# Gated cross-attention block with top-two mixture-of-experts feed-forward

A Trainium2 kernel in raw Bass, and a series of changes to it. Each change is traced through the code, then its result is given.

The first part runs over eight batches as a software pipeline in which each full `Iteration` works on the tail of one batch, the attention of the current one and the preparation of the next. TensorE issues score and value matmuls over 52 steps and slips at most one small `fill` per step into the PSUM tensor `spare`, handed over by `fill_ready` and `fill_taken`. VectorE takes maxima, normalisation statistics and the routing steps, ScalarE the exponentials, GpSimd the value weighting and the scatter of routed rows, and SP the loads and stores. The second part walks over 39 blocks of 256 routed rows, with the expert weights in two slots, and adds the scaled results into `out`. Engines are ordered by semaphores, most of whose targets are running totals over batches or blocks.

## The inputs

The reference program's inputs, by name, type and shape:

~~~text
x: float32 [8, 512, 256]
ctx_1024: float32 [8, 1601, 256]
g_xattn: float32 [1]
g_ffn: float32 [1]
L0_xattn_Wq: float32 [256, 256]
L0_xattn_Wk: float32 [256, 256]
L0_xattn_Wv: float32 [256, 256]
L0_xattn_Wo: float32 [256, 256]
L0_ffn_router_w: float32 [8, 256]
L0_ffn_w1: float32 [8, 256, 1024]
L0_ffn_w2: float32 [8, 1024, 256]
~~~

## The kernel

This version passes the check below. Parts that the changes do not touch are left out, as marked.

~~~python
from contextlib import ExitStack
import concourse.bass as bass
from concourse import mybir
ALU = mybir.AluOpType
ACT = mybir.ActivationFunctionType
AX = mybir.AxisListType
F32 = mybir.dt.float32
BF16 = mybir.dt.bfloat16
I32 = mybir.dt.int32
U32 = mybir.dt.uint32
SP_ENGINE = mybir.EngineType.SP
P = 128
B, N, D = 8, 512, 256
L = 1601
H = 16
DH = D // H
E, HID = 8, 1024
EPS = 1e-5
KC = D // P
NT = N // P
LT = (L + P - 1) // P
GH = 4
G = H // GH
STEPS = G * LT
UNITS = 2 * STEPS
RING = 4
SLOTS = 3
K_PART = (0, 0, 0, 1, 1, 1, 2, 2)
Q_PART = (0, 1, 2, 0, 1, 2, 0, 1)
BLOCKS = len(K_PART)
KCHUNK = 4
KCOLS = [(L * i) // KCHUNK for i in range(KCHUNK + 1)]
KCMAX = max(KCOLS[i + 1] - KCOLS[i] for i in range(KCHUNK))
CHUNKS = KC + KC * KCHUNK
VF = (LT + 1) // 2
TOKENS = B * N
ROW = D + 2
BLK = 256
REGION = TOKENS + BLK
SPARE = E * REGION
NBLK = (2 * TOKENS) // BLK + E - 1
LOADS = 16 * 2 * BLOCKS
FILL_AT = {
# ... lines 44 to 53 left out
class Iteration:
    def __init__(self, b, tail=True, cur=True, nxt=True):
        self.b, self.tail, self.cur, self.next = b, tail, cur, nxt
        has = {"tail": tail, "cur": cur, "next": nxt}
# ... lines 58 to 74 left out
    def made(self, name, i):
        return self.base + self.number[(name, i)] + 1
def over_batches(eng, run):
    run(Iteration(-1, tail=False, cur=False))
    run(Iteration(0, tail=False))
    with eng.Fori(1, B - 1) as b:
        run(Iteration(b))
    run(Iteration(B - 1, nxt=False))
    run(Iteration(B, cur=False, nxt=False))
def wait(eng, sem, value):
    if not (isinstance(value, int) and value <= 0):
        eng.wait_ge(sem, value)
def wait_apart(eng, sem, value, passed):
    eng.wait_ge(sem, value)
    eng.sem_inc(passed, 1)
class Chain:
    def __init__(self, eng, sem, before):
        self.eng, self.sem, self.n, self.any = eng, sem, before, False
# ... lines 93 to 95 left out
    def settle(self):
        if self.any:
            self.eng.wait_ge(self.sem, self.n)
def in_turn(chain, steps):
    chain.settle()
    next(steps, None)
def rows_of(lt):
    return min(P, L - lt * P)
def attention_and_routing(nc, keep, x, ctx_t, g_xattn, g_ffn, wq_t, wk_t, wv_t, wo_t, router_t,
# ... lines 105 to 109 left out
    with ExitStack() as ctx:
        def sb(name, shape, dt=F32):
            return ctx.enter_context(nc.sbuf_tensor(name, shape, dt))
        def sem(name):
            return ctx.enter_context(nc.semaphore(name))
# ... lines 115 to 162 left out
        scores = ctx.enter_context(nc.psum_tensor("scores", [P, 2 * SLOTS, N], F32))
        acc = ctx.enter_context(nc.psum_tensor("acc", [P, N], F32))
        spare = ctx.enter_context(nc.psum_tensor("spare", [P, N], F32))
# ... lines 166 to 194 left out
        rstd2_step = sem("rstd2_step")
        rows_ready = sem("rows_ready")
        logits_max = sem("logits_max")
        route_exp = sem("route_exp")
        route_step = sem("route_step")
        place_step = sem("place_step")
        rows_out = sem("rows_out")
        x2_stored = sem("x2_stored")
        centred1 = sem("centred1")
        centred2 = sem("centred2")
        rows1_ready = sem("rows1_ready")
        passed_sp, passed_dve, passed_pool = (sem(f"passed_{e}") for e in ("sp", "dve", "pool"))
        ROUTE_STEPS, PLACE_STEPS = 25, 6
        DVE_SETUP = 5 + 2 * E
        block = ctx.enter_context(nc.Block())
        N_WEIGHTS = 5
        @block.sync
        def _(sp):
            for g_sb, g_in in ((gx, g_xattn), (gf, g_ffn)):
                sp.dma_start(g_sb[:, :], g_in.partition_broadcast(P)).then_inc(gates_in, 16)
            def run(it):
                b = it.b
                if it.next:
                    if it.cur:
                        wait_apart(sp, fill_taken, it.base, passed_sp)
                    sp.dma_start(x_in[:, :, :], x_rows[b + 1]).then_inc(x_loaded, 16)
                    sp.dma_start(ctx_sb[:, :, :], ctx_rows[b + 1]).then_inc(ctx_loaded, 16)
                    if isinstance(b, int) and b < 0:
                        for w_sb, w in ((wq_sb, wq_t), (wk_sb, wk_t), (wv_sb, wv_t), (wo_sb, wo_t), (router_sb, router_t)):
                            sp.dma_start(w_sb[:, :, :], w.rearrange("(k p) n -> p k n", p=P)).then_inc(weights_in, 16)
                if it.cur:
                    wait(sp, scores_ready, b * UNITS)
                    load_stacks(3)
                if it.tail:
                    sp.dma_start(x2[:, :, :], x_rows[b - 1]).then_inc(x2_loaded, 16)
                    sp.wait_ge(fill_taken, it.made("out_proj", 1))
                    sp.dma_start(out_rows[b - 1], x2[:, :, :]).then_inc(x2_stored, 16)
                if it.next:
                    if it.cur:
                        for g in range(G):
                            sp.wait_ge(stack_in[g], (b + 1) * LOADS)
                    for c in range(CHUNKS):
                        sp.wait_ge(parts_ready, (b + 1) * CHUNKS + c + 1)
                        if c < KC:
                            sp.dma_start(q_parts_dram[:, c * P:(c + 1) * P, :].rearrange("s p n -> p s n"),
                                         parts[:, c % 2, :, :]).then_inc(parts_stored[c % 2], 16)
                        else:
                            m, i = (c - KC) // KCHUNK, (c - KC) % KCHUNK
                            n = KCOLS[i + 1] - KCOLS[i]
                            sp.dma_start(k_parts_dram[:, m * P:(m + 1) * P, KCOLS[i]:KCOLS[i + 1]].rearrange("s p n -> p s n"),
                                         parts[:, c % 2, :, 0:n]).then_inc(parts_stored[c % 2], 16)
                    for half in range(2):
                        wait_apart(sp, parts_stored[half], (b + 2) * (CHUNKS // 2) * 16, passed_sp)
                    for g in range(G - 1):
                        if it.cur:
                            sp.wait_ge(scores_ready, b * UNITS + (g + 1) * 2 * LT)
                        load_stacks(g)
                if it.tail:
                    wait_apart(sp, x2_stored, b * 16, passed_sp)
                    wait_apart(sp, rows_ready, 2 * b, passed_sp)
            def load_stacks(g):
                for blk in range(BLOCKS):
                    rows = slice(blk * DH, (blk + 1) * DH)
                    heads = slice(g * GH * DH, (g + 1) * GH * DH)
                    sp.dma_start(q_stack[rows, g, :, :], q_parts_dram[Q_PART[blk], heads, :].rearrange(
                        "(h c) n -> c h n", c=DH)).then_inc(stack_in[g], 16)
                    sp.dma_start(k_stack[rows, g, :, :], k_parts_dram[K_PART[blk], heads, :].rearrange(
                        "(h c) n -> c h n", c=DH)).then_inc(stack_in[g], 16)
            over_batches(sp, run)
        @block.tensor
        def _(pe):
            pe.wait_ge(constants, 1)
            def fill(it, name, i):
                b = it.b
                wait(pe, fill_taken, it.made(name, i) - 1)
                if name == "x_turn":
                    pe.wait_ge(xn_ready, 2 * (b + 2))
                    for t in range(NT):
                        mm = pe.transpose(spare[:, t * P:(t + 1) * P], x_in[:, t, i * P:(i + 1) * P], ident[:, :])
                elif name == "q":
                    for k in range(KC):
                        mm = pe.matmul(spare[:, :], wq_sb[:, k, i * P:(i + 1) * P], x_t[:, k, :],
                                       start=(k == 0), stop=(k == KC - 1))
                elif name == "k":
                    m, c = i // KCHUNK, i % KCHUNK
                    for k in range(KC):
                        mm = pe.matmul(spare[:, 0:KCOLS[c + 1] - KCOLS[c]], wk_sb[:, k, m * P:(m + 1) * P],
                                       ctx_sb[:, k, KCOLS[c]:KCOLS[c + 1]], start=(k == 0), stop=(k == KC - 1))
                elif name == "v":
                    if i == 0:
                        if isinstance(b, int) and b < 0:
                            pe.wait_ge(weights_in, N_WEIGHTS * 16)
                        pe.wait_ge(ctx_loaded, (b + 2) * 16)
                    for lt in range(2 * i, min(2 * i + 2, LT)):
                        r = rows_of(lt)
                        for k in range(KC):
                            mm = pe.matmul(spare[0:r, (lt % 2) * D:(lt % 2 + 1) * D], ctx_sb[:, k, lt * P:lt * P + r],
                                           wv_sb[:, k, :], start=(k == 0), stop=(k == KC - 1))
                elif name == "o_turn":
                    pe.wait_ge(acc_taken, b * G + i + 1 if i < G - 1 else b * G)
                    for t in range(NT):
                        mm = pe.transpose(spare[:, t * P:(t + 1) * P], o_acc[:, t * P:(t + 1) * P], ident[:, :])
                elif name == "attn_turn":
                    for t in range(NT):
                        mm = pe.transpose(spare[:, t * P:(t + 1) * P], attn[:, t, i * P:(i + 1) * P], ident[:, :])
# ... lines 300 to 313 left out
                else:
                    pe.wait_ge(route_step, b * ROUTE_STEPS)
                    pe.matmul(spare[:, 0:NT * E], tri[:, :], chosen[:, :, :], start=True, stop=False)
                    mm = pe.matmul(spare[:, 0:NT * E], ones[:, :], seen_at[:, :, :], start=False, stop=True)
                mm.then_inc(fill_ready, 1)
            def unit_scores(b, s, p):
                u = 2 * s + p
                g, lt = s // LT, s % LT
                if lt == 0 and p == 0:
                    pe.wait_ge(stack_in[g], (b + 1) * LOADS)
                wait(pe, exp_done, b * UNITS + (u - SLOTS + 1 if u >= SLOTS else (-1, 0, -2)[u]))
                for j in (2 * p, 2 * p + 1):
                    r = rows_of(lt)
# ... lines 327 to 329 left out
            def weigh(b, s):
# ... lines 331 to 333 left out
                if lt == 0:
                    wait(pe, acc_taken, b * G + s // LT)
                for j in range(GH):
                    mm = pe.matmul(acc[32 * j:32 * j + 32, :], vz[0:r, s % RING, j, :], probs[0:r, s % RING, j, :],
                                   start=(lt == 0), stop=(lt == LT - 1))
                mm.then_inc(pv_done, 1)
            def run(it):
                for s in range(STEPS):
                    if it.cur:
                        unit_scores(it.b, s, 0)
                    if it.fill(s):
                        fill(it, *it.fill(s))
                    if it.cur:
                        unit_scores(it.b, s, 1)
                    if s >= 2 and it.cur:
                        weigh(it.b, s - 2)
                    if s < 2 and it.tail:
                        weigh(it.b - 1, STEPS + s - 2)
            over_batches(pe, run)
        @block.scalar
        def _(act):
            act.wait_ge(dve_setup, DVE_SETUP)
            act.wait_ge(gates_in, 32)
            act.activation(tgx[:, :], gx[:, :], ACT.Tanh).then_inc(tanh_ready, 1)
            act.activation(tgf[:, :], gf[:, :], ACT.Tanh).then_inc(tanh_ready, 1)
            def take(it, name, i):
                b = it.b
                if name in ("q", "k"):
                    c = i if name == "q" else KC + i
                    n = N if name == "q" else KCOLS[i % KCHUNK + 1] - KCOLS[i % KCHUNK]
                    act.wait_ge(fill_ready, it.made(name, i))
                    wait(act, parts_stored[c % 2], ((b + 1) * (CHUNKS // 2) + c // 2) * 16)
                    act.activation(parts[:, c % 2, 0, 0:n], spare[:, 0:n], ACT.Copy,
                                   scale=D ** -0.5 if name == "q" else 1.0).then_inc(high_ready, 1)
                elif name == "v":
                    act.wait_ge(fill_ready, it.made(name, i))
                    if i == 0 and (not isinstance(b, int) or b > 0):
                        act.wait_ge(vz_ready, b * STEPS)
                    m = min(2, LT - 2 * i)
                    r = rows_of(2 * i) if m == 1 else P
                    act.copy(v_ones[0:r, (b + 1) % 2, 2 * i:2 * i + m, :, 0:DH],
                             spare[0:r, 0:m * D].rearrange("p (t h c) -> p t h c", t=m, h=H)).then_inc(fill_taken, 1)
                elif name == "logits":
                    act.wait_ge(fill_taken, it.made("logits", 0))
                    act.activation(prob[:, 1, :, :], prob[:, 0, :, :], ACT.Exp).then_inc(route_exp, 1)
            def run(it):
                b = it.b
                for s in range(STEPS):
                    if it.fill(s) and it.fill(s)[0] != "logits":
                        take(it, *it.fill(s))
                    if s > 0 and it.fill(s - 1) and it.fill(s - 1)[0] == "logits":
                        take(it, "logits", 0)
                    if not it.cur:
                        continue
                    for p in range(2):
                        u = 2 * s + p
                        lt = s % LT
                        r = rows_of(lt)
                        act.wait_ge(negmax_ready, b * UNITS + u + 1)
                        if p == 0:
                            wait(act, pv_done, b * STEPS + s - RING + 1)
                        for j in (2 * p, 2 * p + 1):
                            e = act.activation(probs[0:r, s % RING, j, :], scores[0:r, 2 * (u % SLOTS) + j % 2, :],
                                               ACT.Exp, bias=negmax[0:r, u % 4, j % 2:j % 2 + 1],
                                               accum_out=z[0:r, s % RING, j:j + 1])
                        e.then_inc(exp_done, 1)
            over_batches(act, run)
        @block.vector
        def _(dve):
            for tile, value in ((v_ones[:, :, :, :, DH], 1.0), (vz[:, :, :, :], 0.0), (minus_half[:, :], -0.5),
                                (zero[:, :], 0.0), (seen[:, :], 0.0)):
                dve.memset(tile, value).then_inc(dve_setup, 1)
            for e in range(E):
                dve.memset(region_at[:, e:e + 1], float(e * REGION)).then_inc(dve_setup, 1)
                dve.memset(first_of[:, e:e + 1], float(E - e)).then_inc(dve_setup, 1)
            dve.wait_ge(dve_setup, DVE_SETUP)
            dve.wait_ge(tanh_ready, 2)
            dve.wait_ge(constants, 1)
            def bc(ap):
                return ap.unsqueeze(2).to_broadcast([P, NT, E])
            def pick(chain, k, values, free):
                chain(dve.tensor_reduce(top[:, k, :], values, AX.X, ALU.max))
                yield
                chain(dve.tensor_tensor(tmp[:, 0, :, :], values, bc(top[:, k, :]), ALU.is_equal))
                yield
                chain(dve.tensor_tensor(tmp[:, 0, :, :], tmp[:, 0, :, :],
                                        first_of[:, :].unsqueeze(1).to_broadcast([P, NT, E]), ALU.mult))
                yield
                chain(dve.tensor_reduce(top[:, free, :], tmp[:, 0, :, :], AX.X, ALU.max))
# ... lines 423 to 425 left out
            def take(it, name, i):
# ... lines 427 to 438 left out
                elif name == "o_turn":
                    of = spare[:, :].rearrange("p (t j c) -> p t j c", t=NT, j=GH)
                    dve.reciprocal(rden[:, :, :], of[:, :, :, DH]).then_inc(rden_ready, 1)
                    dve.wait_ge(rden_ready, b * G + i + 1 if i < G - 1 else b * G)
                    dve.tensor_tensor(attn[:, :, i * GH * DH:(i + 1) * GH * DH].rearrange("p t (j c) -> p t j c", j=GH),
# ... lines 444 to 456 left out
                elif name == "prefix":
                    dve.tensor_tensor(slot[:, :, :], spare[:, 0:NT * E].rearrange("p (t e) -> p t e", t=NT),
                                      region_at[:, :].unsqueeze(1).to_broadcast([P, NT, E]), ALU.add).then_inc(fill_taken, 1)
            def route(b, chain):
                dve.wait_ge(route_exp, b)
                chain(dve.tensor_reduce(top[:, 6, :], prob[:, 1, :, :], AX.X, ALU.add))
                yield
                chain(dve.reciprocal(top[:, 7, :], top[:, 6, :]))
                yield
                chain(dve.tensor_tensor(prob[:, 0, :, :], prob[:, 1, :, :], bc(top[:, 7, :]), ALU.mult))
                yield
                yield from pick(chain, 0, prob[:, 0, :, :], 2)
                chain(dve.tensor_scalar(tmp[:, 0, :, :], one_hot[:, 0, :, :], -2.0, None, ALU.mult))
                yield
                chain(dve.tensor_tensor(prob[:, 2, :, :], prob[:, 0, :, :], tmp[:, 0, :, :], ALU.add))
                yield
                yield from pick(chain, 1, prob[:, 2, :, :], 3)
                chain(dve.tensor_tensor(top[:, 6, :], top[:, 0, :], top[:, 1, :], ALU.add))
                yield
                chain(dve.reciprocal(top[:, 7, :], top[:, 6, :]))
                yield
                chain(dve.tensor_scalar(top[:, 7, :], top[:, 7, :], tgf[:, 0:1], None, ALU.mult))
                yield
                chain(dve.tensor_tensor(top[:, 4:6, :], top[:, 0:2, :],
                                        top[:, 7, :].unsqueeze(1).to_broadcast([P, 2, NT]), ALU.mult))
                yield
                chain(dve.tensor_tensor(chosen[:, :, :], one_hot[:, 0, :, :], one_hot[:, 1, :, :], ALU.add))
                yield
                chain(dve.tensor_copy(seen_at[:, 0, :], seen[:, :]))
                yield
                for t in range(1, NT):
                    chain(dve.tensor_tensor(seen_at[:, t, :], seen_at[:, t - 1, :], chosen[:, t - 1, :], ALU.add))
                    yield
                chain(dve.tensor_tensor(seen[:, :], seen_at[:, NT - 1, :], chosen[:, NT - 1, :], ALU.add))
                yield
            def place_rows(it, chain):
                dve.wait_ge(fill_taken, it.made("prefix", 0))
                chain(dve.tensor_tensor(tmp[:, :, :, :], slot[:, :, :].unsqueeze(1).to_broadcast([P, 2, NT, E]),
                                        one_hot[:, :, :, :], ALU.mult))
                yield
                chain(dve.tensor_reduce(top[:, 6:8, :], tmp[:, :, :, :], AX.X, ALU.add))
                yield
                chain(dve.tensor_copy(place[:, :, :], top[:, 6:8, :]))
                yield
                chain(dve.tensor_copy(routed_rows[:, :, :, D], top[:, 4:6, :]))
                yield
                chain(dve.tensor_copy(routed_rows[:, :, :, D + 1].bitcast(U32),
                                      token[:, :].unsqueeze(1).to_broadcast([P, 2, NT])))
                yield
                chain(dve.tensor_scalar(token[:, :], token[:, :], float(N), None, ALU.add))
                yield
# ... lines 508 to 514 left out
            def run(it):
                b = it.b
                for s in range(STEPS):
                    for p in range(2):
                        if it.cur:
                            u = 2 * s + p
                            r = rows_of(s % LT)
                            dve.wait_ge(scores_ready, b * UNITS + u + 1)
                            dve.tensor_reduce(negmax[0:r, u % 4, :], scores[0:r, 2 * (u % SLOTS):2 * (u % SLOTS) + 2, :],
                                              AX.X, ALU.max, negate=True).then_inc(negmax_ready, 1)
                        if p == 0 and s == 2 and it.tail:
                            take_acc(b - 1, G - 1)
                        if p == 0 and it.cur and s in (LT + 2, 2 * LT + 2, 3 * LT + 2):
                            take_acc(b, s // LT - 1)
                        if p == 1 and s == 0 and it.tail:
                            reciprocals(b - 1, STEPS - 1)
                        if p == 1 and s > 0 and it.cur:
                            reciprocals(b, s - 1)
                        f = it.fill(s)
                        if f and f[0] != "v" and p == (f[0] in ("q", "k")):
                            take(it, *f)
                        if p == 1 and it.tail and s == 7:
                            dve.wait_ge(fill_taken, it.made("out_proj", 1))
                        if p == 1 and it.tail and s in (8, 9):
                            for t in range(2 * (s - 8), 2 * (s - 8) + 2):
                                dve.bn_stats(stats2[:, t, :], x2[:, t, :]).then_inc(stats2_done, 1)
                        if p == 1 and it.tail and s == 10:
                            wait_apart(dve, stats2_done, b * NT, passed_dve)
                            for t in range(NT):
                                dve.bn_aggr(mv2[:, t, :], stats2[:, t, :]).then_inc(mv2_ready, 1)
                        if p == 0 and it.next and 10 <= s < 10 + NT:
                            t = s - 10
                            if t == 0:
                                dve.wait_ge(x_loaded, (b + 2) * 16)
                            dve.bn_stats(stats1[:, t, :], x_in[:, t, :]).then_inc(stats_done, 1)
                        if p == 1 and it.next and s == 14:
                            wait_apart(dve, stats_done, (b + 2) * NT, passed_dve)
                            for t in range(NT):
                                dve.bn_aggr(mv1[:, t, :], stats1[:, t, :]).then_inc(mv_ready, 1)
                        if it.tail and s == 22 and p == 0:
                            routing = Chain(dve, route_step, (b - 1) * ROUTE_STEPS)
                            route_steps = route(b, routing)
                        if it.tail and 22 <= s < 22 + (ROUTE_STEPS + 1) // 2:
                            in_turn(routing, route_steps)
                        if it.tail and s == 38 and p == 0:
                            routing.settle()
                            placing = Chain(dve, place_step, (b - 1) * PLACE_STEPS)
                            place_steps = place_rows(it, placing)
                        if it.tail and 38 <= s < 38 + PLACE_STEPS // 2:
                            in_turn(placing, place_steps)
            over_batches(dve, run)
        @block.gpsimd
        def _(pool):
            pool.memset(ident[:, :], 0.0).then_inc(keep["built"], 1)
            pool.memset(tri[:, :], 1.0).then_inc(keep["built"], 1)
            pool.memset(ones[:, :], 1.0).then_inc(keep["built"], 1)
            pool.memset(pad_row[:, 0:D + 1], 0.0).then_inc(keep["built"], 1)
            pool.iota(token[:, :], pattern=[[P, NT]], base=0, channel_multiplier=1,
                      allow_small_or_imprecise_dtypes=True).then_inc(keep["built"], 1)
            pool.iota(pad_row[:, D + 1:D + 2].bitcast(U32), pattern=[[0, 1]], base=TOKENS,
                      channel_multiplier=1).then_inc(keep["built"], 1)
            pool.wait_ge(keep["built"], 6)
            pool.affine_select(out=ident[:, :], in_=ident[:, :], compare_op=ALU.not_equal, fill=1.0, base=0,
                               pattern=[[-1, P]], channel_multiplier=1).then_inc(keep["built"], 1)
            pool.affine_select(out=tri[:, :], in_=tri[:, :], compare_op=ALU.is_gt, fill=0.0, base=0,
                               pattern=[[1, P]], channel_multiplier=-1).then_inc(keep["built"], 1)
            pool.wait_ge(keep["built"], 8)
            pool.drain().then_inc(constants, 1)
            pool.dma_start(out[TOKENS:TOKENS + P, :], pad_row[:, 0:D]).then_inc(rows_out, 16)
            pool.wait_ge(dve_setup, DVE_SETUP)
            def one_over_deviation(mv, rstd, step, before):
                pool.tensor_scalar(rstd[:, 0, :], mv[:, :, 1], EPS, None, ALU.add).then_inc(step, 1)
                pool.wait_ge(step, before + 1)
                pool.tensor_tensor(rstd[:, 1, :], rstd[:, 0, :], minus_half[:, :], ALU.pow).then_inc(step, 1)
                pool.wait_ge(step, before + 2)
            def by_row(op, out, in0, factor, half):
                t = slice(2 * half, 2 * half + 2)
                return pool.tensor_tensor(out[:, t, 0:D], in0[:, t, 0:D], factor[:, t].unsqueeze(2).to_broadcast([P, 2, D]), op)
            def weigh_values(b, s):
                g, lt = s // LT, s % LT
                r = rows_of(lt)
                pool.wait_ge(rz_ready, b * STEPS + s + 1)
                wait(pool, pv_done, b * STEPS + s - RING + 1)
                pool.tensor_tensor(vz[0:r, s % RING, :, 0:DH + 1], v_ones[0:r, b % 2, lt, g * GH:(g + 1) * GH, :],
                                   rz[0:r, s % RING, :].unsqueeze(2).to_broadcast([r, GH, DH + 1]),
                                   ALU.mult).then_inc(vz_ready, 1)
            def run(it):
                b = it.b
                for s in range(STEPS):
                    if s == 0 and it.cur:
                        pool.wait_ge(fill_taken, it.base)
                    if it.cur and s >= 1:
                        weigh_values(b, s - 1)
                    if it.tail and s == 0:
                        weigh_values(b - 1, STEPS - 1)
                    if it.tail and s == 11:
                        wait_apart(pool, mv2_ready, b * NT, passed_pool)
                        one_over_deviation(mv2, rstd2, rstd2_step, (b - 1) * 2)
                        pool.wait_ge(rows_out, (b - 1) * 2 * NT * 16 + 16)
                    if it.tail and s in (11, 12):
                        by_row(ALU.subtract, routed_rows[:, 1, :, :], x2, mv2[:, :, 0], s - 11).then_inc(centred2, 1)
                    if it.tail and s in (12, 13):
                        pool.wait_ge(centred2, 2 * b)
                        by_row(ALU.mult, routed_rows[:, 0, :, :], routed_rows[:, 1, :, :], rstd2[:, 1, :], s - 12).then_inc(rows_ready, 1)
                    if it.tail and s in (14, 15):
                        pool.wait_ge(rows_ready, 2 * b)
                        by_row(ALU.mult, routed_rows[:, 1, :, :], routed_rows[:, 1, :, :], rstd2[:, 1, :], s - 14).then_inc(rows1_ready, 1)
                    if it.next and s == 15:
                        wait_apart(pool, mv_ready, (b + 2) * NT, passed_pool)
                        one_over_deviation(mv1, rstd1, rstd_step, (b + 1) * 2)
                    if it.next and s in (16, 17):
                        by_row(ALU.subtract, x_in, x_in, mv1[:, :, 0], s - 16).then_inc(centred1, 1)
                    if it.next and s in (18, 19):
                        pool.wait_ge(centred1, 2 * (b + 2))
                        by_row(ALU.mult, x_in, x_in, rstd1[:, 1, :], s - 18).then_inc(xn_ready, 1)
                    f = it.fill(s - 1) if s else None
                    if f and f[0] in ("q", "k"):
                        name, i = f
                        c = i if name == "q" else KC + i
                        n = N if name == "q" else KCOLS[i % KCHUNK + 1] - KCOLS[i % KCHUNK]
                        pool.wait_ge(middle_ready, (b + 1) * CHUNKS + c + 1)
                        pool.tensor_tensor(parts[:, c % 2, 2, 0:n], resid[:, c % 2, 0:n], parts[:, c % 2, 1, 0:n],
                                           ALU.subtract).then_inc(parts_ready, 1)
                    f = it.fill(s)
                    if f and f[0] in ("q", "k"):
                        name, i = f
                        c = i if name == "q" else KC + i
                        n = N if name == "q" else KCOLS[i % KCHUNK + 1] - KCOLS[i % KCHUNK]
                        pool.wait_ge(fill_taken, it.made(name, i))
                        pool.tensor_tensor(parts[:, c % 2, 1, 0:n], resid[:, c % 2, 0:n], zero[:, 0:1].to_broadcast([P, n]),
                                           ALU.add).then_inc(middle_ready, 1)
                    if it.tail and STEPS - 2 * NT <= s:
                        k, t = (s - STEPS + 2 * NT) // NT, (s - STEPS + 2 * NT) % NT
                        if s == STEPS - 2 * NT:
                            pool.wait_ge(rows1_ready, 2 * b)
                            wait_apart(pool, place_step, b * PLACE_STEPS, passed_pool)
                        pool.indirect_dma_start(
                            out=routed, out_offset=bass.IndirectOffsetOnAxis(place[:, k, t:t + 1], 0),
                            in_=routed_rows[:, k, t, :], in_offset=None).then_inc(rows_out, 16)
            over_batches(pool, run)
            pool.wait_ge(rows_out, B * 2 * NT * 16 + 16)
def experts(nc, keep, w1, w2, routed, out):
    ident, ones, seen, pad_row = keep["ident"], keep["ones"], keep["seen"], keep["pad_row"]
    HC = HID // P
    HB = BLK // P
    w1_rows = w1.rearrange("e (k p) h -> e p k h", p=P)
    w2_rows = w2.rearrange("e (k p) c -> e p k c", p=P)
    MIDDLE = NBLK - 5
    assert MIDDLE % 2 == 0
    with ExitStack() as ctx:
        def sb(name, shape, dt=F32):
            return ctx.enter_context(nc.sbuf_tensor(name, shape, dt))
        def psum(name, shape):
            return ctx.enter_context(nc.psum_tensor(name, shape, F32))
        def sem(name):
            return ctx.enter_context(nc.semaphore(name))
# ... lines 671 to 699 left out
        pads_in = sem("pads_in")
        rows_in = [sem(f"rows_in_{slot}") for slot in range(2)]
        w1_in = [sem(f"w1_in_{slot}") for slot in range(2)]
        w2_in = [sem(f"w2_in_{slot}") for slot in range(2)]
        turned = sem("turned")
        rows_taken = sem("rows_taken")
        gates_taken = sem("gates_taken")
        hidden_ready = sem("hidden_ready")
        gelu_done = sem("gelu_done")
        y_ready = sem("y_ready")
        scaled = sem("scaled")
        added = sem("added")
        passed_sp, passed_pool = (sem(f"passed_in_experts_{e}") for e in ("sp", "pool"))
        block = ctx.enter_context(nc.Block())
        def over_blocks(eng, run):
            run(1, 1, False)
            run(2, 0, False)
            with eng.Fori(0, MIDDLE // 2) as i:
                run(i * 2 + 3, 1, False)
                run(i * 2 + 4, 0, False)
            run(NBLK - 2, (NBLK - 2) % 2, False)
            run(NBLK - 1, (NBLK - 1) % 2, True)
        @block.sync
        def _(sp):
            sp.wait_ge(plan_ready, 1)
            with sp.Fori(0, E) as e:
                at = nc.values_load(plan[0:1, 2, bass.ds(e, 1)], engines=[SP_ENGINE], min_val=0, max_val=SPARE)
                for half in range(HB):
                    sp.dma_start(routed[bass.ds(at + half * P, P), :], pad_row[:, :]).then_inc(pads_in, 16)
            for half in range(HB):
                sp.dma_start(routed[SPARE + half * P:SPARE + (half + 1) * P, :], pad_row[:, :]).then_inc(pads_in, 16)
            sp.wait_ge(pads_in, (E + 1) * HB * 16)
            def load(j, slot):
                e = nc.values_load(plan[0:1, 0, bass.ds(j, 1)], engines=[SP_ENGINE], min_val=0, max_val=E - 1)
                at = nc.values_load(plan[0:1, 1, bass.ds(j, 1)], engines=[SP_ENGINE], min_val=0, max_val=SPARE)
                wait(sp, rows_taken, j - 1)
                wait(sp, gates_taken, j - 1)
                sp.dma_start(rows[:, slot, :, :], routed[bass.ds(at, BLK), :].rearrange("(h p) c -> p h c", p=P)).then_inc(rows_in[slot], 16)
                if not isinstance(j, int) or j > 1:
                    wait_apart(sp, hidden_ready, (j - 1) * (HC // 2), passed_sp)
                sp.dma_start(w1_sb[:, slot, :, :], w1_rows[e]).then_inc(w1_in[slot], 16)
                if not isinstance(j, int) or j > 1:
                    wait_apart(sp, y_ready, (j - 1) * HB, passed_sp)
                sp.dma_start(w2_sb[:, slot, :, :], w2_rows[e]).then_inc(w2_in[slot], 16)
            load(0, 0)
            load(1, 1)
            with sp.Fori(0, (NBLK - 3) // 2) as i:
                load(i * 2 + 2, 0)
                load(i * 2 + 3, 1)
            load(NBLK - 1, (NBLK - 1) % 2)
        @block.tensor
        def _(pe):
            pe.wait_ge(numbers, 1)
            pe.matmul(ps_count[:, 0:E], ones[:, :], seen[:, :], start=True, stop=True).then_inc(counted, 1)
            def turn(j, slot):
                pe.wait_ge(rows_in[slot], (j // 2 + 1) * 16)
                wait(pe, rows_taken, j)
                for k in range(KC):
                    for half in range(HB):
                        mm = pe.transpose(ps_rows[:, (k * HB + half) * P:(k * HB + half + 1) * P],
                                          rows[:, slot, half, k * P:(k + 1) * P], ident[:, :])
                mm.then_inc(turned, 1)
            def first(j, slot):
                pe.wait_ge(rows_taken, j + 1)
                pe.wait_ge(w1_in[slot], (j // 2 + 1) * 16)
                for h in range(HC):
                    if h % 2 == 0:
                        wait(pe, gelu_done, (j - 1) * (HC // 2) + h // 2 + 1)
                    for k in range(KC):
                        mm = pe.matmul(ps_hidden[:, h // 2, (h % 2) * BLK:(h % 2 + 1) * BLK],
                                       w1_sb[:, slot, k, h * P:(h + 1) * P], rows_t[:, slot, k, :],
                                       start=(k == 0), stop=(k == KC - 1))
                    if h % 2:
                        mm.then_inc(hidden_ready, 1)
            def second(j, slot, half):
                if half == 0:
                    pe.wait_ge(w2_in[slot], (j // 2 + 1) * 16)
                    pe.wait_ge(gelu_done, (j + 1) * (HC // 2))
                    wait(pe, scaled, (j - 1) * HB)
                for h in range(HC):
                    mm = pe.matmul(ps_y[:, slot, half * D:(half + 1) * D], hidden[:, slot, h, half * P:(half + 1) * P],
                                   w2_sb[:, slot, h, :], start=(h == 0), stop=(h == HC - 1))
                mm.then_inc(y_ready, 1)
            def run(j, slot, last):
                first(j, slot)
                second(j - 1, 1 - slot, 0)
                if not last:
                    turn(j + 1, 1 - slot)
                second(j - 1, 1 - slot, 1)
            turn(0, 0)
            first(0, 0)
            turn(1, 1)
            over_blocks(pe, run)
            for half in range(HB):
                second(NBLK - 1, (NBLK - 1) % 2, half)
        @block.scalar
        def _(act):
            def run(j, slot, last):
                for q in range(HC // 2):
                    act.wait_ge(hidden_ready, j * (HC // 2) + q + 1)
                    if q == 0:
                        wait(act, y_ready, (j - 1) * HB)
                    act.activation(hidden[:, slot, 2 * q:2 * q + 2, :].rearrange("p h n -> p (h n)"), ps_hidden[:, q, :],
                                   ACT.Gelu).then_inc(gelu_done, 1)
            run(0, 0, False)
            over_blocks(act, run)
        @block.vector
        def _(dve):
# ... lines 808 to 840 left out
            def take_gates(j, slot):
                wait(dve, added, (j - 1) * HB * 16)
                dve.wait_ge(rows_in[slot], (j // 2 + 1) * 16)
                dve.tensor_copy(gate_token[:, slot, :, :], rows[:, slot, :, D:ROW]).then_inc(gates_taken, 1)
            def scale(j, slot, half):
                dve.wait_ge(y_ready, (j + 1) * HB)
                dve.tensor_scalar(result[:, slot, half, :], ps_y[:, slot, half * D:(half + 1) * D],
                                  gate_token[:, slot, half, 0:1], None, ALU.mult).then_inc(scaled, 1)
            def run(j, slot, last):
                if not last:
                    take_rows(j + 1, 1 - slot)
                for half in range(HB):
                    if half == 0:
                        dve.wait_ge(gates_taken, j)
                        wait(dve, added, (j - 2) * HB * 16)
                    scale(j - 1, 1 - slot, half)
                if not last:
                    take_gates(j + 1, 1 - slot)
# ... lines 859 to 863 left out
            for half in range(HB):
                if half == 0:
                    dve.wait_ge(gates_taken, NBLK)
                    wait(dve, added, (NBLK - 2) * HB * 16)
                scale(NBLK - 1, (NBLK - 1) % 2, half)
        @block.gpsimd
        def _(pool):
            pool.iota(number[:, :], pattern=[[1, NBLK]], base=0, channel_multiplier=0,
                      allow_small_or_imprecise_dtypes=True).then_inc(numbers, 1)
            def add(j, slot):
                for half in range(HB):
                    pool.wait_ge(scaled, j * HB + half + 1)
                    if not (isinstance(j, int) and j == 0 and half == 0):
                        wait_apart(pool, added, (j * HB + half) * 16, passed_pool)
                    pool.indirect_dma_start(
                        out=out, out_offset=bass.IndirectOffsetOnAxis(gate_token[:, slot, half, 1:2].bitcast(U32), 0),
                        in_=result[:, slot, half, :], in_offset=None, compute_op=ALU.add).then_inc(added, 16)
            add(0, 0)
            over_blocks(pool, lambda j, slot, last: add(j, slot))
            pool.wait_ge(added, NBLK * HB * 16)
def flamingo_block(nc, x, ctx_t, g_xattn, g_ffn, wq_t, wk_t, wv_t, wo_t, router_t, w1, w2, out):
    routed = nc.dram_tensor("routed", (SPARE + BLK, ROW), F32, kind="Internal").ap()
    q_parts_dram = nc.dram_tensor("q_parts", (3, D, N), BF16, kind="Internal").ap()
    k_parts_dram = nc.dram_tensor("k_parts", (3, D, L), BF16, kind="Internal").ap()
    with ExitStack() as ctx:
        keep = {name: ctx.enter_context(nc.sbuf_tensor(name, [P, n], F32))
                for name, n in (("ident", P), ("tri", P), ("ones", P), ("seen", E), ("pad_row", ROW))}
        keep["built"] = ctx.enter_context(nc.semaphore("built"))
# ... lines 892 to 894 left out
def kernel(**inputs):
# ... lines 896 to 915 left out
    args = [nc.dram_tensor(f"in_{name}", a.shape, mybir.dt.from_np(a.dtype), kind="ExternalInput").ap()
            for name, a in given]
    out = nc.dram_tensor("out", (TOKENS + P, D), F32, kind="ExternalOutput").ap()
# ... lines 919 to 922 left out
~~~

## The check

Each version is built for the chip and then run in the instruction-level simulator with its race detector on. The run must end, and the outputs must be finite and agree with the reference within bounds. A version can fail by a data race (a PSUM bank conflict among them), a semaphore race, a deadlock, NaN or inf, wrong values, a read of memory that it has not written, or a refusal by the build. The simulator fills memory that was never written with NaN and refuses most reads of bytes that still belong to an earlier tile.

## Change 1, to the kernel above

~~~diff
--- before.py
+++ after.py
@@ -562,6 +562,10 @@
                             place_steps = place_rows(it, placing)
                         if it.tail and 38 <= s < 38 + PLACE_STEPS // 2:
                             in_turn(placing, place_steps)
+            dve.wait_ge(dve_setup, 1)
+            dve.wait_ge(dve_setup, 1)
+            dve.drain().then_inc(dve_setup, 1)
+            dve.wait_ge(dve_setup, 2)
             over_batches(dve, run)
         @block.gpsimd
         def _(pool):
@@ -581,7 +585,7 @@
             pool.wait_ge(keep["built"], 8)
             pool.drain().then_inc(constants, 1)
             pool.dma_start(out[TOKENS:TOKENS + P, :], pad_row[:, 0:D]).then_inc(rows_out, 16)
-            pool.wait_ge(dve_setup, DVE_SETUP)
+            pool.wait_ge(dve_setup, 2)
             def one_over_deviation(mv, rstd, step, before):
                 pool.tensor_scalar(rstd[:, 0, :], mv[:, :, 1], EPS, None, ALU.add).then_inc(step, 1)
                 pool.wait_ge(step, before + 1)
~~~

The change adds two waits on `dve_setup`, a drain that increments it and a further wait on VectorE before `over_batches`, and makes GpSimd wait for 2 instead of `DVE_SETUP`. Two things are to be checked: whether every GpSimd access to `minus_half`, `zero`, `v_ones` and `vz` is ordered after VectorE's memsets, and whether the remaining waits on `dve_setup` keep their meaning with the drain's extra increment.

VectorE enters `over_batches(dve, run)` behind `dve.wait_ge(dve_setup, DVE_SETUP)`, with `DVE_SETUP` = 5 + 16 = 21, one increment per memset. The Trainium skill's page "PSUM — Partial Sum Buffer" says such an increment fires on completion, so everything in VectorE's `run` follows all 21 memsets. GpSimd's wait for 2 alone does not cover `minus_half` and `zero`. But GpSimd reads `minus_half` only behind `mv_ready` or `mv2_ready`, raised by `bn_aggr` in that `run`. `zero` is read behind `fill_taken` for a `q` or `k` fill; ScalarE's `take` gives those only `high_ready`, and the step is left to VectorE's `take`. `v_ones` and `vz` are touched first in `weigh_values` of batch 0, after GpSimd's `mv_ready` wait at `s == 15` of the opening iteration. Every access is ordered.

The drain is issued only after 21 has been reached and makes 22. It cannot stand in for a memset, so ScalarE's wait for 21 keeps its meaning. VectorE's new waits for 1, 1 and 2 find at least 21 and pass.

Verdict: it passes the check.

Result: the version passed the check.

## Change 2, on top of change 1

~~~diff
--- before.py
+++ after.py
@@ -204,8 +204,7 @@
         centred2 = sem("centred2")
         rows1_ready = sem("rows1_ready")
         passed_sp, passed_dve, passed_pool = (sem(f"passed_{e}") for e in ("sp", "dve", "pool"))
-        ROUTE_STEPS, PLACE_STEPS = 25, 6
-        DVE_SETUP = 5 + 2 * E
+        ROUTE_STEPS, PLACE_STEPS = 26, 6
         block = ctx.enter_context(nc.Block())
         N_WEIGHTS = 5
         @block.sync
@@ -250,7 +249,7 @@
                             sp.wait_ge(scores_ready, b * UNITS + (g + 1) * 2 * LT)
                         load_stacks(g)
                 if it.tail:
-                    wait_apart(sp, x2_stored, b * 16, passed_sp)
+                    sp.wait_ge(x2_stored, b * 16)
                     wait_apart(sp, rows_ready, 2 * b, passed_sp)
             def load_stacks(g):
                 for blk in range(BLOCKS):
@@ -272,19 +271,19 @@
                     for t in range(NT):
                         mm = pe.transpose(spare[:, t * P:(t + 1) * P], x_in[:, t, i * P:(i + 1) * P], ident[:, :])
                 elif name == "q":
+                    if i == 0 and isinstance(b, int) and b < 0:
+                        pe.wait_ge(weights_in, N_WEIGHTS * 16)
                     for k in range(KC):
                         mm = pe.matmul(spare[:, :], wq_sb[:, k, i * P:(i + 1) * P], x_t[:, k, :],
                                        start=(k == 0), stop=(k == KC - 1))
                 elif name == "k":
+                    if i == 0:
+                        pe.wait_ge(ctx_loaded, (b + 2) * 16)
                     m, c = i // KCHUNK, i % KCHUNK
                     for k in range(KC):
                         mm = pe.matmul(spare[:, 0:KCOLS[c + 1] - KCOLS[c]], wk_sb[:, k, m * P:(m + 1) * P],
                                        ctx_sb[:, k, KCOLS[c]:KCOLS[c + 1]], start=(k == 0), stop=(k == KC - 1))
                 elif name == "v":
-                    if i == 0:
-                        if isinstance(b, int) and b < 0:
-                            pe.wait_ge(weights_in, N_WEIGHTS * 16)
-                        pe.wait_ge(ctx_loaded, (b + 2) * 16)
                     for lt in range(2 * i, min(2 * i + 2, LT)):
                         r = rows_of(lt)
                         for k in range(KC):
@@ -352,7 +351,6 @@
             over_batches(pe, run)
         @block.scalar
         def _(act):
-            act.wait_ge(dve_setup, DVE_SETUP)
             act.wait_ge(gates_in, 32)
             act.activation(tgx[:, :], gx[:, :], ACT.Tanh).then_inc(tanh_ready, 1)
             act.activation(tgf[:, :], gf[:, :], ACT.Tanh).then_inc(tanh_ready, 1)
@@ -400,13 +398,14 @@
             over_batches(act, run)
         @block.vector
         def _(dve):
-            for tile, value in ((v_ones[:, :, :, :, DH], 1.0), (vz[:, :, :, :], 0.0), (minus_half[:, :], -0.5),
-                                (zero[:, :], 0.0), (seen[:, :], 0.0)):
-                dve.memset(tile, value).then_inc(dve_setup, 1)
+            dve.memset(vz[:, :, :, :], 0.0)
+            dve.memset(v_ones[:, :, :, :, :], 1.0)
+            dve.memset(minus_half[:, :], -0.5)
+            dve.memset(zero[:, :], 0.0)
+            dve.memset(seen[:, :], 0.0).then_inc(dve_setup, 1)
             for e in range(E):
-                dve.memset(region_at[:, e:e + 1], float(e * REGION)).then_inc(dve_setup, 1)
-                dve.memset(first_of[:, e:e + 1], float(E - e)).then_inc(dve_setup, 1)
-            dve.wait_ge(dve_setup, DVE_SETUP)
+                dve.memset(region_at[:, e:e + 1], float(e * REGION))
+                dve.memset(first_of[:, e:e + 1], float(E - e))
             dve.wait_ge(tanh_ready, 2)
             dve.wait_ge(constants, 1)
             def bc(ap):
@@ -554,7 +553,7 @@
                         if it.tail and s == 22 and p == 0:
                             routing = Chain(dve, route_step, (b - 1) * ROUTE_STEPS)
                             route_steps = route(b, routing)
-                        if it.tail and 22 <= s < 22 + (ROUTE_STEPS + 1) // 2:
+                        if it.tail and 22 <= s < 22 + ROUTE_STEPS // 2:
                             in_turn(routing, route_steps)
                         if it.tail and s == 38 and p == 0:
                             routing.settle()
~~~

The change sets `ROUTE_STEPS` to 26, leaves one `dve_setup` increment on the memsets, drops ScalarE's setup wait, memsets all of `v_ones`, and moves the `weights_in` and `ctx_loaded` waits. Two things are to be checked: whether `route` increments `route_step` `ROUTE_STEPS` times per batch, and whether the `v` fills and ScalarE's copies follow the loads of `wv_sb` and `ctx_sb` and the memset of `v_ones`.

`route` prints 15 `chain(...)` calls outside `pick`, and two runs of `pick` add an even number, so a batch's total is odd and cannot be 26. The `prefix` wait for `b * ROUTE_STEPS` is therefore wrong, but the first `prefix` belongs to iteration 1, two iterations after the opening one.

In the version it starts from, TensorE's only printed waits on `weights_in` and `ctx_loaded` stand in the `v` branch, and the `q` and `k` fills read `wq_sb`, `wk_sb` and `ctx_sb` under them; so `v` 0 precedes both in TensorE's order. The waits now sit in `q` 0 and `k` 0, behind it. When `v` 0 issues its matmul on `ctx_sb` and `wv_sb`, TensorE has passed only the wait on `constants`, which does not depend on `ctx_loaded`. SP's load of `ctx_sb` is not waited for, and the matmul reads bytes never written.

ScalarE's copy into `v_ones` is also no longer ordered behind VectorE's memset, which now covers the same columns. That copy waits for the fill, so the read of `ctx_sb` is met first.

Verdict: it reads memory that it has not written, or goes out of bounds.

Result: the version read memory that it had not written, or went out of bounds.

~~~text
RuntimeError: Attempt to read data for sbuf tensor ctx_sb (id: 16) accessed memory that's uninitialized
~~~

## Change 3, to the kernel above

~~~diff
--- before.py
+++ after.py
@@ -709,7 +709,7 @@
         y_ready = sem("y_ready")
         scaled = sem("scaled")
         added = sem("added")
-        passed_sp, passed_pool = (sem(f"passed_in_experts_{e}") for e in ("sp", "pool"))
+        passed_pool = sem("passed_in_experts")
         block = ctx.enter_context(nc.Block())
         def over_blocks(eng, run):
             run(1, 1, False)
@@ -735,11 +735,9 @@
                 wait(sp, rows_taken, j - 1)
                 wait(sp, gates_taken, j - 1)
                 sp.dma_start(rows[:, slot, :, :], routed[bass.ds(at, BLK), :].rearrange("(h p) c -> p h c", p=P)).then_inc(rows_in[slot], 16)
-                if not isinstance(j, int) or j > 1:
-                    wait_apart(sp, hidden_ready, (j - 1) * (HC // 2), passed_sp)
+                wait(sp, hidden_ready, (j - 1) * (HC // 2))
                 sp.dma_start(w1_sb[:, slot, :, :], w1_rows[e]).then_inc(w1_in[slot], 16)
-                if not isinstance(j, int) or j > 1:
-                    wait_apart(sp, y_ready, (j - 1) * HB, passed_sp)
+                wait(sp, y_ready, (j - 1) * HB)
                 sp.dma_start(w2_sb[:, slot, :, :], w2_rows[e]).then_inc(w2_in[slot], 16)
             load(0, 0)
             load(1, 1)
~~~

The change replaces SP's guarded `wait_apart` calls on `hidden_ready` and `y_ready` in `load` by plain `wait` calls, and leaves `passed_pool` as the only such semaphore in `experts`. Two things are to be checked: whether each load into `w1_sb` still follows the last `first` that reads its slot, and whether each load into `w2_sb` still follows the last `second` that reads its slot.

`HC` is 8, so `first` raises `hidden_ready` four times per block, on the last matmul of each odd `h`. Slot `j % 2` of `w1_sb` last served block `j - 2`, and the blocks 0 to `j - 2` give (j - 1) · 4, which is the awaited `(j - 1) * (HC // 2)`. The Trainium skill's page "TensorE: Matmul & The Clock Gate" states that matmuls complete in program order, so this total means every read of the old weights is over. For `j` = 0 and 1 the value is -4 and 0, and `wait` emits nothing, just as the guard `j > 1` did.

`second` raises `y_ready` once per half, `HB` = 2 per block. Blocks 0 to `j - 2` give (j - 1) · 2, the awaited `(j - 1) * HB`. Between the two halves of `second(j - 2)` TensorE runs `turn` for block `j`, which needs `rows_in`; SP issues that `rows` load before both waits, so no circle forms.

Of the synchronisation only `passed_sp` with its increments is gone, and no printed line awaits it. GpSimd's `wait_apart` on `added` still has `passed_pool`.

Verdict: it passes the check.

Result: the version passed the check.
